# A change to a kernel

A Trainium2 kernel in raw Bass. Each change is traced through the code before it is run; then its result is given, and at the end why.

## The inputs

The reference program's inputs, by name, type and shape:

~~~text
x: float32 [256, 1024]
src: int32 [8192]
dst: int32 [8192]
L0_gnn_W_hh: float32 [2048, 1024]
L0_gnn_b_hh: float32 [1024]
L0_gnn_W_oo: float32 [2048, 1024]
L0_gnn_b_oo: float32 [1024]
L0_gnn_W_ho: float32 [2048, 1024]
L0_gnn_b_ho: float32 [1024]
L0_gnn_W_a: float32 [1024, 1]
L0_gnn_b_a: float32 [1]
L0_gnn_W_hn: float32 [2048, 1024]
L0_gnn_b_hn: float32 [1024]
L0_gnn_W_on: float32 [2048, 1024]
L0_gnn_b_on: float32 [1024]
L0_ffn_hasher_w: float32 [32, 1024]
L0_ffn_keys: float32 [256, 32]
L0_ffn_values_down: float32 [256, 1024, 32]
L0_ffn_values_up: float32 [256, 32, 1024]
L0_ffn_scale: float32 [1]
~~~

## The kernel

This version passes the check below. Parts that the changes do not touch are left out, as marked.

~~~python
from contextlib import ExitStack
import concourse.bass as bass
from concourse import mybir
from concourse.alu_op_type import AluOpType as ALU
F32 = mybir.dt.float32
F32R = mybir.dt.float32r
BF16 = mybir.dt.bfloat16
F16 = mybir.dt.float16
I32 = mybir.dt.int32
U32 = mybir.dt.uint32
ACT = mybir.ActivationFunctionType
RMAX = bass.bass_isa.ReduceOp.max
P = 128
N = 256
NT = N // P
D = 1024
C = D // P
HALF = 512
NH = 64
PADN = N + 2 * NH
PADZ = N + NH
E = 8192
ET = E // P
HEAD = 6
FIRST_TILE = [0, 1, HEAD]
JT = ET - HEAD
NBK = 16
WN = JT + NBK
COLS = HEAD + WN
CHUNK = 4
REGS = 8
ROW = 80
CHUNKS = (JT + CHUNK - 1) // CHUNK
STACK_BASE = (64, 0, 128, 192)
STACK_HI = (0, 64, 0, 64)
STACK_BLOCK = (1, 0, 2, 3)
PART = 16
XP = 256
PD = 32
TOPK = 4
GX = 16
NG = XP // GX
UNIT = 4096
WUNITS = 20
SLOT_W = WUNITS // 2
LAST = SLOT_W + NG
EPS = 1e-5
NEVER = -3.0e38
BLOCKS = GX * PD // P
def gnn_ffn(nc, x, src, dst, W_hh, b_hh, W_oo, b_oo, W_ho, b_ho, W_a, b_a, W_hn, b_hn, W_on, b_on,
            hasher_w, keys, values_down, values_up, scale, out):
    ctx = ExitStack()
    with ctx:
        def sb(name, shape, dt=F32, where=ctx):
            return where.enter_context(nc.sbuf_tensor(name, shape, dt))
        def sem(name):
            return ctx.enter_context(nc.semaphore(name))
# ... lines 58 to 69 left out
        iota = sb("iota", [P, N])
        iota16 = sb("iota16", [P, N], F16)
        node = sb("node", [P, 2])
        block_pos = sb("block_pos", [P, 4])
# ... lines 74 to 86 left out
        segmax = sb("segmax", [P, N])
        segall = sb("segall", [P, N])
# ... lines 89 to 93 left out
        idx_col = sb("idx_col", [P, 2, ET])
# ... lines 95 to 119 left out
            tab_src = sb("tab_src", [P, 4, D], F32R, edge)
# ... lines 121 to 151 left out
        with ExitStack() as late:
            pT = sb("pT", [P, NT, N], F32, late)
            rden = sb("rden", [P, N], F32, late)
            with ExitStack() as pairs:
                head_src = sb("head_src", [P, HEAD, N], F16, pairs)
                head_dst = sb("head_dst", [P, 2, 2, N], F16, pairs)
                oh_dst = sb("oh_dst", [P, 2, WN, NH], F16, pairs)
            junk2 = oh_dst[:, 0, 0:16, :].bitcast(BF16).rearrange("p (s k) n -> p s (k n)", s=4)
            zT_hi = sb("zT_hi", [P, C, PADZ], F32R, late)
            zT_lo = sb("zT_lo", [P, C, PADZ], F32R, late)
        hT_sb = sb("hT_sb", [PD, N])
        top = sb("top", [P, NT, 8])
        topi = sb("topi", [P, NT, 8], U32)
        topf = sb("topf", [P, NT, 8])
        tope = sb("tope", [P, NT, 8])
        tsum = sb("tsum", [P, NT, 2])
        route = sb("route", [P, NT, XP])
        act_g = sb("act_g", [P, NT, GX * PD])
        gw = sb("gw", [P, NT, GX * PD])
        gT_hi = sb("gT_hi", [P, BLOCKS, N], F32R)
        gT_lo = sb("gT_lo", [P, BLOCKS, N], F32R)
        ps = ctx.enter_context(nc.psum_tensor("ps", [P, 8 * HALF], F32))
        def bank(b, n=1):
            return ps[:, b * HALF:(b + n) * HALF]
        def pairs_hl(b):
            return bank(4 + b)[0:NH, :].rearrange("p (k a n) -> p k a n", k=4, a=2)
        turned_cn = [[bank(4 * k + 2 * t, 2).rearrange("p (c n) -> p c n", c=C) for t in range(NT)]
                     for k in range(2)]
        high_cn = bank(4, 4).rearrange("p (c n) -> p c n", c=C)
        x_loaded = [sem(f"x_loaded{t}") for t in range(NT)]
        idx_loaded = sem("idx_loaded")
        small_loaded = sem("small_loaded")
        edge_loaded = sem("edge_loaded")
        first_batch = sem("first_batch")
        batch_loaded = sem("batch_loaded")
        loaded = [sem(f"loaded{s}") for s in range(2)]
        loaded_late = [sem(f"loaded_late{s}") for s in range(2)]
        hi_ready = [sem(f"hi_ready{s}") for s in range(2)]
        lo_ready = [sem(f"lo_ready{s}") for s in range(2)]
        used = [sem(f"used{s}") for s in range(2)]
        consts = sem("consts")
        pool_chain = sem("pool_chain")
        chain = sem("chain")
        var_ready = sem("var_ready")
        root_ready = sem("root_ready")
        norm_ready = sem("norm_ready")
        nfhi_ready = sem("nfhi_ready")
        nflo_ready = sem("nflo_ready")
        turned = sem("turned")
        turned_hi = sem("turned_hi")
# ... lines 202 to 226 left out
        headsrc_ready = sem("headsrc_ready")
# ... lines 228 to 232 left out
        tabhi_ready = sem("tabhi_ready")
        tablo_ready = sem("tablo_ready")
        onehot_ready = sem("onehot_ready")
        gap_ready = sem("gap_ready")
        gathered = sem("gathered")
        pen_ready = sem("pen_ready")
        dot_done = sem("dot_done")
        seg_done = sem("seg_done")
        segall_ready = sem("segall_ready")
        peak_done = sem("peak_done")
# ... lines 243 to 275 left out
        def pair_of(i):
            return (2, 0, 1, 2, 0, 2)[i]
        def rows(w, half, quarter):
            v = w[half * D:(half + 1) * D, :].rearrange("(p c) n -> p c n", c=C)
            return v[:, 4 * quarter:4 * quarter + 4, :]
# ... lines 281 to 286 left out
        def half(t, s, j, down=False):
            if down:
                return t[:, s, :].rearrange("p (n k) -> p n k", n=GX)[:, :, j * 4 * PD:(j + 1) * 4 * PD]
            return t[:, s, j * UNIT // 2:(j + 1) * UNIT // 2]
        def tokens(t3, c, t):
            return t3[:, c, NH:NH + P] if t == 0 else t3[:, c, 4 * NH:PADN]
        def token_columns(k, t):
            if t == 1:
                return ((4 * NH, 0, P),)
            return ((NH, NH, NH), (2 * NH, 0, NH)) if k == 0 else ((2 * NH, 0, P),)
        block = ctx.enter_context(nc.Block())
        @block.sync
        def _(sp):
# ... lines 300 to 302 left out
            for u in range(WUNITS):
                s, n = u % 2, u // 2
                if u == 16:
                    sp.wait_ge(seg_done, COLS)
                    for t in range(NT):
                        sp.dma_start(xt[:, t, :], x_v[:, t, :]).then_inc(x_again, 16)
                    sp.dma_start(hash_w[:], hasher_w).then_inc(hash_loaded, 16)
                    sp.dma_start(keys_n[:], keys.rearrange("(t p) w -> p t w", p=P)).then_inc(hash_loaded, 16)
                for j, there in enumerate((loaded, loaded_late)):
                    if n:
                        sp.wait_ge(lo_ready[s], 2 * n - 1 + j)
                    two = raw[:, s, :].rearrange("p (c n) -> p c n", c=4)[:, 2 * j:2 * j + 2, :]
                    sp.dma_start(two, unit_source[u][:, 2 * j:2 * j + 2, :]).then_inc(there[s], 16)
                if u == 1:
# ... lines 317 to 321 left out
                    sp.dma_start(wa_b, W_a.rearrange("n a -> (n a)").partition_broadcast(P)).then_inc(edge_loaded, 16)
            sp.wait_ge(lo_ready[0], 2 * SLOT_W)
            sp.dma_start(raw_down, down_v[:, 0:GX, :]).then_inc(loaded[0], 16)
            with sp.Fori(0, NG - 1) as g:
                sp.wait_ge(lo_ready[0], 2 * g + 2 * (SLOT_W + 1))
                sp.dma_start(raw_down, down_v[:, bass.ds((g + 1) * GX, GX), :]).then_inc(loaded[0], 16)
                sp.wait_ge(lo_ready[1], 2 * g + 2 * SLOT_W)
                sp.dma_start(raw_up[1], up_v[:, bass.ds(g * BLOCKS, BLOCKS), :]).then_inc(loaded[1], 16)
            sp.wait_ge(lo_ready[0], 2 * LAST)
            sp.dma_start(raw_up[0], up_v[:, (NG - 1) * BLOCKS:NG * BLOCKS, :]).then_inc(loaded[0], 16)
            out_v = out.rearrange("(t p) n -> p t n", p=P)
# ... lines 333 to 338 left out
        def _(pool):
# ... lines 340 to 343 left out
            def constant(ins):
                made[0] += 1
                ins.then_inc(consts, 1)
                pool.wait_ge(consts, made[0])
            nc.gpsimd.memset(ident[:], 0.0).then_inc(pool_chain, 1)
            nc.gpsimd.memset(sel_ones[:], 1.0).then_inc(pool_chain, 1)
            pool.wait_ge(pool_chain, 2)
            constant(nc.gpsimd.affine_select(out=ident[:], in_=ident[:], compare_op=ALU.not_equal, fill=1.0,
                                             base=0, pattern=[[-1, P]], channel_multiplier=1))
# ... lines 353 to 374 left out
            constant(nc.gpsimd.tensor_copy(ident16[:], ident[:]))
            constant(nc.gpsimd.memset(ones16[:], 1.0))
            constant(nc.gpsimd.affine_select(out=below16[:], in_=ones16[:], compare_op=ALU.is_gt, fill=0.0,
                                             base=0, pattern=[[1, P]], channel_multiplier=-1))
            def head_destinations(i):
                if i >= 3:
                    pool.wait_ge(gathered, i - 1)
                for b in range(4):
                    last = nc.gpsimd.tensor_scalar(ohx[:, i % 2, 4 + b, :], idx_b[:, 1, i * P:(i + 1) * P],
                                                   block_pos[:, b:b + 1], None, ALU.is_equal)
                last.then_inc(headdst_pool, 1)
            pool.wait_ge(batch_loaded, 32)
            head_destinations(1)
            head_destinations(2)
            pool.wait_ge(sorted_ready, 1)
            for n in range(CHUNKS):
                if n >= 2:
                    pool.wait_ge(permuted, n - 1)
                if 1 <= n <= HEAD - 3:
                    head_destinations(n + 2)
                for j in range(CHUNK * n, min(CHUNK * n + CHUNK, JT)):
                    last = nc.gpsimd.tensor_scalar(chunk_row[:, n % 2, j % CHUNK, :], iota16[:, 0:P], keep[:, 3, j:j + 1],
                                                   None, ALU.is_equal)
                last.then_inc(row_ready, 1)
            pool.wait_ge(decoded, 1)
            pool.wait_ge(gathered, HEAD)
            for w in range(WN):
                nc.gpsimd.tensor_scalar(same[:, w % 2, :], iota16[:, 1:NH + 1], slot_idx[:, 1, w:w + 1], None,
                                        ALU.is_equal).then_inc(win_same, 1)
                nc.gpsimd.tensor_scalar(oh_src[:, w, :], iota16[:, 1:NH + 1], slot_idx[:, 0, w:w + 1], None,
                                        ALU.is_equal).then_inc(win_src, 1)
                pool.wait_ge(win_same, w + 1)
                nc.gpsimd.tensor_scalar(pen[:, w, :], same[:, w % 2, :], 1.0, -NEVER,
                                        ALU.subtract, ALU.mult).then_inc(win_pen, 1)
            def pool_lo(s, n, parts=(0, 1), down=False):
                for j in parts:
                    pool.wait_ge(hi_ready[s], 2 * n + j + 1)
                    nc.gpsimd.tensor_tensor(half(wlo, s, j, down), half(raw, s, j, down),
                                            half(whi, s, j, down).bitcast(F32), ALU.subtract)\
                        .then_inc(lo_ready[s], 1)
            pool.wait_ge(seg_done, COLS)
            nc.gpsimd.partition_all_reduce(segall[:], segmax[:], P, RMAX).then_inc(segall_ready, 1)
            for i in range(HEAD):
                nc.gpsimd.tensor_scalar(head_src[:, i, :], iota16[:], idx_col[:, 0, i:i + 1], None,
                                        ALU.is_equal).then_inc(headsrc_ready, 1)
            nc.gpsimd.memset(ones[:], 1.0).then_inc(pool_chain, 1)
            pool.wait_ge(paired, 1)
            nc.gpsimd.memset(zT_hi[:, :, NH:2 * NH].bitcast(F32), 0.0).then_inc(z_zeroed, 1)
            nc.gpsimd.memset(zT_lo[:, :, NH:2 * NH].bitcast(F32), 0.0).then_inc(z_zeroed, 1)
            pool_lo(0, SLOT_W, down=True)
            pool_lo(0, SLOT_W + 1, parts=(0,), down=True)
        @block.scalar
        def _(act):
            for a, ends in enumerate((src, dst)):
                act.dma_start(idx_b[:, a, 0:P], ends[0:P].partition_broadcast(P)).then_inc(first_batch, 16)
            act.dma_start(idx_rows[:, 0, :], src.rearrange("(t p) -> t p", p=P)).then_inc(idx_loaded, 16)
            act.dma_start(idx_rows[:, 1, :], dst.rearrange("(t p) -> t p", p=P)).then_inc(idx_loaded, 16)
            def root(k, first, last):
                act.wait_ge(var_ready, k)
                nc.scalar.activation(ln[:, 1, first:last], ln[:, 0, first:last], ACT.Sqrt).then_inc(root_ready, 1)
            def turn_hi(k):
                for t in range(NT):
                    act.wait_ge(turned, NT * k + t + 1)
                    for to, at, w in token_columns(k, t):
                        last = nc.scalar.activation(nT_hi[:, :, to:to + w], turned_cn[k][t][:, :, at:at + w], ACT.Copy)
                    last.then_inc(turned_hi, 1)
            def hi(s, n, first=False, down=False, other=False, parts=(0, 1)):
                for j in parts:
                    act.wait_ge(loaded_late[s] if j and n < SLOT_W else loaded[s], 16 * n + 16)
                    if not first:
                        act.wait_ge(used[s], 2 * n + (0 if other else j - 1))
                    nc.scalar.activation(half(whi, s, j, down), half(raw, s, j, down), ACT.Copy)\
                        .then_inc(hi_ready[s], 1)
# ... lines 448 to 463 left out
            def table_hi(k, h):
                for t in range(NT):
                    if t == 0:
                        act.wait_ge(table_done, 2 * (k - 1) + h + 1)
                    else:
                        act.wait_ge(used[1], 4 * k + 2 * h + 2)
                    act.wait_ge(gathered, FIRST_TILE[k])
                    if k == 1 and h == 1:
                        act.wait_ge(sorted_ready, 1)
# ... lines 473 to 476 left out
            def rank_rows():
                act.wait_ge(ranked, 1)
                for k in range(2):
                    last = nc.scalar.activation(place[:, 8 * k:8 * k + 8, :].rearrange("p k j -> p (k j)"),
                                                bank(6 + k)[:, 0:8 * JT], ACT.Copy)
                nc.scalar.activation(total[:], bank(7)[:, HALF - NBK:HALF], ACT.Copy).then_inc(rank_out, 1)
# ... lines 483 to 492 left out
            for i in range(WN // 2):
# ... lines 494 to 496 left out
                else:
                    act.wait_ge(seg_done, HEAD)
                nc.scalar.activation(gap, bank(i % 2), ACT.Abs, bias=rel_neg[:, 0:1]).then_inc(gap_ready, 1)
                act.wait_ge(gap_ready, i + 1)
                if i >= 2:
                    act.wait_ge(gathered, HEAD + 2 * i - 2)
                nc.scalar.activation(ring[:, i % 2, :, :].rearrange("p n e -> p (n e)"), gap, ACT.Relu,
                                     bias=1.0, scale=-1.0).then_inc(onehot_ready, 1)
# ... lines 505 to 537 left out
            def silu(g):
                act.wait_ge(used[0], 2 * g + 2 * (SLOT_W + 1))
                nc.scalar.activation(act_g[:].rearrange("p t n -> p (t n)"), d_cols, ACT.Silu)\
                    .then_inc(silu_ready, 1)
            def gT_hi_part(g, to=gT_hi):
                act.wait_ge(gT_done, g + 1)
                nc.scalar.activation(to[:].rearrange("p b n -> p (b n)"), t_cols, ACT.Copy)\
                    .then_inc(gThi_ready, 1)
# ... lines 546 to 559 left out
        def _(dve):
            links = [0]
            def link(ins):
                links[0] += 1
                ins.then_inc(chain, 1)
                dve.wait_ge(chain, links[0])
            def lo(s, n, down=False, parts=(0, 1)):
                for j in parts:
                    dve.wait_ge(hi_ready[s], 2 * n + (j + 1))
                    nc.vector.tensor_tensor(half(wlo, s, j, down), half(raw, s, j, down),
                                            half(whi, s, j, down).bitcast(F32), ALU.subtract)\
                        .then_inc(lo_ready[s], 1)
            def layer_norm(k, tiles, meanwhile=None):
                for t in tiles:
                    if k == 1:
# ... lines 575 to 595 left out
                for t in tiles:
                    nc.vector.tensor_scalar(nf[:, t, :], xt[:, t, :], mv[:, t, 0:1], ln[:, 4, t:t + 1],
                                            ALU.subtract, ALU.mult).then_inc(norm_ready, 1)
            def turn_lo(k):
                for t in range(NT):
                    dve.wait_ge(turned_hi, NT * k + t + 1)
                    for to, at, w in token_columns(k, t):
                        last = nc.vector.tensor_tensor(nT_lo[:, :, to:to + w], turned_cn[k][t][:, :, at:at + w],
                                                       nT_hi[:, :, to:to + w].bitcast(F32), ALU.subtract)
                    last.then_inc(turned_lo, 1)
            def pick():
                dve.wait_ge(consts, 6)
                dve.wait_ge(first_batch, 32)
                for a in range(2):
                    for j, number in enumerate((row_no[:, 0:1], node[:, 1:2])):
                        last = nc.vector.tensor_scalar(head_pick[:, j * N + a * P:j * N + (a + 1) * P], idx_b[:, a, 0:P],
                                                       number, None, ALU.is_equal)
                last.then_inc(picker_ready, 1)
# ... lines 614 to 628 left out
            def head_onehot(i):
                dve.wait_ge(batch_loaded, 32)
                if i >= 3:
                    dve.wait_ge(gathered, i - 1)
                for b in range(4):
                    last = nc.vector.tensor_scalar(ohx[:, i % 2, b, :], idx_b[:, 0, i * P:(i + 1) * P],
                                                   block_pos[:, b:b + 1], None, ALU.is_equal)
                last.then_inc(head_ready, 1)
# ... lines 637 to 650 left out
            def bucket_counts():
                dve.wait_ge(counted, 1)
                link(nc.vector.tensor_copy(count16[:], bank(7)[0:JT, HALF - 2 * NBK:HALF - NBK]))
                nc.vector.tensor_tensor(earlier[:], count16[:].unsqueeze(2).to_broadcast([JT, NBK, JT]),
                                        below16[0:JT, 0:JT].unsqueeze(1).to_broadcast([JT, NBK, JT]), ALU.mult)\
                    .then_inc(counts_ready, 1)
# ... lines 657 to 677 left out
            def window_rows():
# ... lines 679 to 693 left out
                nc.vector.scalar_tensor_tensor(out=win_row[:, 3, 0:WN], in0=kind, scalar=float(N),
                                               in1=win_row[:, 2, 0:WN], op0=ALU.mult, op1=ALU.add).then_inc(pair_column, 1)
                dve.wait_ge(pair_column, 1)
                nc.vector.tensor_scalar(win_row[:, 3, 0:WN], win_row[:, 3, 0:WN], 2.0, None, ALU.mult).then_inc(windows_ready, 1)
            def chunk_columns(n):
                dve.wait_ge(sorted_ready, 1)
# ... lines 700 to 706 left out
                nc.vector.tensor_tensor(equal, iota16[:, 0:WN].unsqueeze(1).to_broadcast([P, count, WN]),
                                        keep[:, 2, some].unsqueeze(2).to_broadcast([P, count, WN]),
                                        ALU.is_equal).then_inc(equal_ready, 1)
                dve.wait_ge(equal_ready, n + 1)
                for a in range(2):
# ... lines 712 to 714 left out
            def decode():
                dve.wait_ge(permuted, CHUNKS)
                values = bank(6)[:, 0:2 * WN].rearrange("p (a w) -> p a w", a=2)
                nc.vector.tensor_copy(slot_idx16[:], values)
                nc.vector.tensor_copy(slot_idx[:], values).then_inc(decoded, 1)
# ... lines 720 to 726 left out
            dve.wait_ge(smallT, 1)
            nc.vector.tensor_copy(idx_col[:].rearrange("p a t -> p (a t)"), bank(6)[:, 0:2 * ET]).then_inc(small_ready, 1)
            lo(0, 2)
            def table_lo(k, h):
                tab = (tab_src, tab_dst)[h]
                for q in range(4):
                    at, b = STACK_HI[q], STACK_BLOCK[q]
                    dve.wait_ge(tabhi_ready, 8 * (k - 1) + 4 * h + q + 1)
                    nc.vector.tensor_tensor(tab[NH - at:P - at, b, :], bank(4 * h + 2 * (q // 2), 2)[at:at + NH, :],
                                            tab[at:at + NH, b, :].bitcast(F32), ALU.subtract).then_inc(tablo_ready, 1)
            def dot(i, q):
                dve.wait_ge(gathered, i + 1)
                nc.vector.scalar_tensor_tensor(out=bank(q, 2), in0=bank(q, 2), scalar=0.0, in1=wa_b[:],
                                               op0=ALU.max, op1=ALU.mult,
                                               accum_out=logit[:, i:i + 1]).then_inc(dot_done, 1)
            def edge_tile(i, q):
                dot(i, 2 * q)
                if i:
                    dve.wait_ge(seg_done, i)
                nc.vector.tensor_scalar(pen_head[:], iota[:], idx_col[:, 1, i:i + 1], NEVER,
                                        ALU.not_equal, ALU.mult).then_inc(pen_ready, 1)
                dve.wait_ge(pen_ready, i + 1)
                dve.wait_ge(dot_done, i + 1)
                nc.vector.scalar_tensor_tensor(out=segmax[:], in0=pen_head[:], scalar=logit[:, i:i + 1],
                                               in1=segmax[:], op0=ALU.add, op1=ALU.max).then_inc(seg_done, 1)
            dve.wait_ge(edge_loaded, 32)
            dve.wait_ge(small_ready, 1)
# ... lines 754 to 767 left out
            for i in range(1, HEAD):
# ... lines 769 to 771 left out
                chunk_columns(i + 1)
            lo(1, 4)
            for n in range(HEAD + 1, HEAD + 5):
                chunk_columns(n)
            lo(0, 5)
            for n in range(HEAD + 5, CHUNKS):
                chunk_columns(n)
            decode()
            table_lo(2, 0)
            lo(1, 5)
            window_rows()
            lo(0, 6)
            table_lo(2, 1)
            def block_columns(g):
                some = slice(g * REGS, min((g + 1) * REGS, WN))
                return nc.values_load_multi_w_load_instructions(
                    win_row[0:1, 2, some], engines=[dve.engine], min_val=0, max_val=3 * NH,
                    skip_runtime_bounds_check_because="three comparisons with 0 or 1 as result, times 64")[1]
            def window_peak(w, at):
                dve.wait_ge(win_pen, w + 1)
                dve.wait_ge(dot_done, HEAD + w + 1)
                dve.wait_ge(seg_done, HEAD + w)
                some = segmax[:, bass.ds(at, NH)]
                nc.vector.scalar_tensor_tensor(out=some, in0=pen[:, w, :], scalar=logit[:, HEAD + w:HEAD + w + 1],
                                               in1=some, op0=ALU.add, op1=ALU.max).then_inc(seg_done, 1)
            dve.wait_ge(windows_ready, 1)
            for w in range(WN):
                dot(HEAD + w, 2 + 2 * (w % 3))
                if w == 24:
                    lo(1, 6)
                if w:
                    window_peak(w - 1, at)
                if w % REGS == 0:
                    columns = block_columns(w // REGS)
                at = columns[w % REGS]
            window_peak(WN - 1, at)
            dve.wait_ge(seg_done, COLS)
            link(nc.vector.tensor_scalar(logit[:], logit[:], ba_b[:, 0:1], None, ALU.add))
            dve.wait_ge(segall_ready, 1)
            for i in range(HEAD):
                if i >= 4:
                    dve.wait_ge(peak_done, i - 3)
                nc.vector.scalar_tensor_tensor(out=junk2[:, i % 4, :], in0=iota[:], scalar=idx_col[:, 1, i:i + 1],
                                               in1=segall[:], op0=ALU.is_equal, op1=ALU.mult,
                                               accum_out=peak[:, i:i + 1]).then_inc(peak_done, 1)
            for w in range(WN):
                if w % REGS == 0:
                    columns = block_columns(w // REGS)
                if w in (24, 56):
                    lo(w // 56, 7)
                dve.wait_ge(peak_done, HEAD + w - 3)
                nc.vector.scalar_tensor_tensor(out=junk2[:, (HEAD + w) % 4, 0:NH], in0=iota[:, 1:NH + 1],
                                               scalar=slot_idx[:, 1, w:w + 1],
                                               in1=segall[:, bass.ds(columns[w % REGS], NH)], op0=ALU.is_equal,
                                               op1=ALU.mult, accum_out=peak[:, HEAD + w:HEAD + w + 1]).then_inc(peak_done, 1)
            dve.wait_ge(peak_done, COLS)
            link(nc.vector.tensor_scalar(peak[:], peak[:], ba_b[:, 0:1], None, ALU.add))
            nc.vector.tensor_tensor(peak[:], logit[:], peak[:], ALU.subtract).then_inc(diff_ready, 1)
            dve.wait_ge(ex_ready, 2)
            link(nc.vector.tensor_copy(ex_hi[:], ex_16[:]))
            nc.vector.tensor_tensor(ex_lo[:], ex[:], ex_hi[:], ALU.subtract).then_inc(ex_split, 1)
            dve.wait_ge(ex_split, 1)
            for i in range(HEAD):
                if i >= 2:
                    dve.wait_ge(head_paired, i - 1)
                for part, e in enumerate((ex_hi, ex_lo)):
                    last = nc.vector.tensor_scalar(head_dst[:, i % 2, part, :], iota16[:], idx_col[:, 1, i:i + 1],
                                                   e[:, i:i + 1], ALU.is_equal, ALU.mult)
                last.then_inc(headdst_ready, 1)
                if i == 1:
                    for n in range((WN + PART - 1) // PART):
                        some = slice(n * PART, min((n + 1) * PART, WN))
                        cols = slice(HEAD + some.start, HEAD + some.stop)
                        for part, e in enumerate((ex_hi, ex_lo)):
                            last = nc.vector.scalar_tensor_tensor(
                                out=oh_dst[:, part, some, :], in0=pen[:, some, :], scalar=0.0,
                                in1=e[:, cols].unsqueeze(2).to_broadcast([P, some.stop - some.start, NH]),
                                op0=ALU.is_equal, op1=ALU.mult)
                        last.then_inc(oh_ready, 1)
            for b in range(4):
                dve.wait_ge(pT_hi, b + 1)
                o = pT[(b % 2) * NH:(b % 2) * NH + NH, b // 2, :].rearrange("p (k n) -> p k n", k=4)
                nc.vector.tensor_tensor(o, pairs_hl(b)[:, :, 1, :], o, ALU.add).then_inc(pT_ready, 1)
            dve.wait_ge(den_ready, 1)
            link(nc.vector.tensor_scalar(rden[:], bank(6)[:, 0:N], 1e-30, None, ALU.max))
            link(nc.vector.reciprocal(rden[:], rden[:]))
            for t in range(NT):
                last = nc.vector.tensor_tensor(pT[:, t, :], pT[:, t, :], rden[:], ALU.mult)
            last.then_inc(pTn_ready, 1)
            dve.wait_ge(hash_turned, 1)
            nc.vector.tensor_copy(hashT[:].rearrange("p c w -> p (c w)"), bank(7)[:, 0:C * PD])
            nc.vector.tensor_copy(keysT[:], bank(7)[0:PD, XP:2 * XP]).then_inc(hash_ready, 1)
            lo(0, 8)
            dve.wait_ge(zhi_ready, 1)
            nc.vector.tensor_tensor(zT_lo[:, :, 0:NH], high_cn[:, :, 0:NH], zT_hi[:, :, 0:NH].bitcast(F32),
                                    ALU.subtract)
            nc.vector.tensor_tensor(zT_lo[:, :, 2 * NH:PADZ], high_cn[:, :, NH:N],
                                    zT_hi[:, :, 2 * NH:PADZ].bitcast(F32), ALU.subtract).then_inc(zlo_ready, 1)
            lo(1, 8)
            lo(0, 9)
            lo(1, 9)
            dve.wait_ge(x_again, 16 * NT)
            for t in range(NT):
# ... lines 875 to 907 left out
            def weigh(g):
                dve.wait_ge(silu_ready, g + 1)
                for t in range(NT):
                    w = route[:, t, bass.ds(g * GX, GX)].unsqueeze(2).to_broadcast([P, GX, PD])
                    last = nc.vector.tensor_tensor(gw[:, t, :].rearrange("p (n w) -> p n w", n=GX),
                                                   act_g[:, t, :].rearrange("p (n w) -> p n w", n=GX), w, ALU.mult)
                last.then_inc(gw_ready, 1)
            def gT_lo_part(g, to=gT_lo, part_hi=gT_hi):
                dve.wait_ge(gThi_ready, g + 1)
                nc.vector.tensor_tensor(to[:].rearrange("p b n -> p (b n)"), bank(6, 2),
                                        part_hi[:].rearrange("p b n -> p (b n)").bitcast(F32), ALU.subtract)\
                    .then_inc(gTlo_ready, 1)
            weigh(0)
            dve.wait_ge(lo_ready[0], 2 * (SLOT_W + 1) + 1)
            lo(0, SLOT_W + 1, down=True, parts=(1,))
            for t in range(NT):
# ... lines 924 to 934 left out
            for n in range(2 * NT):
                t, cols = n // 2, slice((n % 2) * HALF, (n % 2 + 1) * HALF)
                dve.wait_ge(summed, n + 1)
                nc.vector.scalar_tensor_tensor(out=xt[:, t, cols], in0=bank(n), scalar=scale_b[:, 0:1],
                                               in1=xt[:, t, cols], op0=ALU.mult, op1=ALU.add).then_inc(out_ready, 1)
        @block.tensor
        def _(pe):
            def transpose(o, i):
                k = i.shape[0]
                return nc.tensor.transpose(o, i, ident[0:k, 0:k])
            def turn(k):
                for t in range(NT):
                    pe.wait_ge(norm_ready, k * NT + t + 1)
                    for c in range(C):
                        last = transpose(turned_cn[k][t][:, c, :],
                                         nf[:, t, :].rearrange("p (q c) -> p c q", c=C)[:, c, :])
                    last.then_inc(turned, 1)
# ... lines 952 to 966 left out
            def three(o, a_hi, a_lo, b_hi, b_lo, start, stop):
                nc.tensor.matmul(o, a_hi, b_hi, start=start, stop=False)
                nc.tensor.matmul(o, a_lo, b_hi, start=False, stop=False)
                return nc.tensor.matmul(o, a_hi, b_lo, start=False, stop=stop)
            def add_bias(o, rows, g, start=True, stop=False):
                cols = slice(g * HALF, (g + 1) * HALF)
                nc.tensor.matmul(o, rows, bias_hi[:, cols], start=start, stop=False)
                return nc.tensor.matmul(o, rows, bias_lo[:, cols], start=False, stop=stop)
            w_hi = [whi[:, s, :].rearrange("p (c n) -> p c n", c=4) for s in range(2)]
            w_lo = [wlo[:, s, :].rearrange("p (c n) -> p c n", c=4) for s in range(2)]
            def window_values(k, g, most):
                some = slice(g * REGS, min((g + 1) * REGS, WN))
                return nc.values_load_multi_w_load_instructions(
                    win_row[0:1, k, some], engines=[pe.engine], min_val=0, max_val=most,
                    skip_runtime_bounds_check_because="a count of 0 to 3 of comparisons, times a constant")[1]
            def gather(q, hot, a, b):
                for h in range(2):
                    nc.tensor.matmul(bank(q + h), hot[:, 0, :], src_rows[:, bass.ds(a + h * HALF, HALF)],
                                     start=True, stop=False)
                    last = nc.tensor.matmul(bank(q + h), hot[:, 1, :], dst_rows[:, bass.ds(b + h * HALF, HALF)],
                                            start=False, stop=True)
                last.then_inc(gathered, 1)
            def gather_head(i):
                q, oh = 2 * pair_of(i), ohx[:, i % 2, :, :]
                for side, tab in enumerate((tab_src, tab_dst)):
                    for n, b in enumerate(STACK_BLOCK):
                        if i == 1:
                            pe.wait_ge(tablo_ready, 4 * side + n + 1)
                        for h in range(2):
                            last = nc.tensor.matmul(bank(q + h), oh[:, 4 * side + b, :],
                                                    tab[:, b, h * HALF:(h + 1) * HALF],
                                                    start=side == 0 and n == 0, stop=side == 1 and n == 3)
                last.then_inc(gathered, 1)
            def count_buckets():
                pe.wait_ge(bucket_ready, 1)
                for k in range(NBK):
                    last = nc.tensor.matmul(bank(7)[0:JT, HALF - 2 * NBK + k:HALF - 2 * NBK + k + 1],
                                            in_bucket[:, k, :], ones16[:, 0:1], start=True, stop=True)
                last.then_inc(counted, 1)
            def rank_edges():
                pe.wait_ge(counts_ready, 1)
                nc.tensor.matmul(bank(7)[:, HALF - NBK:HALF], ones16[0:JT, :], count16[:], start=True, stop=True)
                for k in range(2):
                    some = slice(8 * k, 8 * k + 8)
                    o = bank(6 + k)[:, 0:8 * JT]
                    nc.tensor.matmul(o, below16[:], in_bucket[:, some, :].rearrange("p k j -> p (k j)"),
                                     start=True, stop=False)
                    last = nc.tensor.matmul(o, ones16[0:JT, :], earlier[:, some, :].rearrange("p k j -> p (k j)"),
                                            start=False, stop=True)
                last.then_inc(ranked, 1)
            def permute(n):
                pe.wait_ge(row_ready, n + 1)
                pe.wait_ge(col_ready, n + 1)
                for j in range(CHUNK * n, min(CHUNK * n + CHUNK, JT)):
                    last = nc.tensor.matmul(bank(6)[:, 0:2 * WN], chunk_row[:, n % 2, j % CHUNK, :],
                                            chunk_col[:, n % 2, j % CHUNK, :], start=j == 0, stop=j == JT - 1)
                last.then_inc(permuted, 1)
            def spread(i):
                if i >= 2:
                    pe.wait_ge(gap_ready, i - 1)
                for n in range(4):
                    w, a = 2 * i + n // 2, n % 2
                    last = nc.tensor.matmul(bank(i % 2)[:, n * P:(n + 1) * P],
                                            slot_idx16[:, a, w:w + 1].to_broadcast([P, P]), ident16[:],
                                            start=True, stop=True)
                last.then_inc(bcast_done, 1)
            def between(k, h, c):
                if k == 1 and h == 0 and c == 3:
                    count_buckets()
                if k == 1 and h == 0 and c == 6:
                    rank_edges()
                if k == 2 and h == 0:
                    permute(HEAD - 1 + c)
                if k == 2 and h == 1 and c == C // 2 - 1:
                    pe.wait_ge(tablo_ready, 12)
                    pe.wait_ge(decoded, 1)
                    spread(0)
                    spread(1)
            def project(k, h):
# ... lines 1046 to 1049 left out
                def add(c, t):
                    s, cc = c // 4, c % 4
                    for g in range(2):
                        last = three(bank(4 * h + 2 * t + g), tokens(nT_hi, c, t), tokens(nT_lo, c, t),
                                     w_hi[s][:, cc, g * HALF:(g + 1) * HALF],
                                     w_lo[s][:, cc, g * HALF:(g + 1) * HALF],
                                     start=h == 0 and c == 0, stop=c == C - 1)
                    return last
                def ready(c):
                    if c % 2 == 0:
                        pe.wait_ge(lo_ready[c // 4], 2 * (2 * k + h) + (c % 4) // 2 + 1)
                together = C if h == 0 else C // 2
                for c in range(together):
# ... lines 1063 to 1080 left out
            for h in range(2):
                for s in range(2):
                    if h == 0:
                        pe.wait_ge(featlo_ready, s + 1)
                    for cc in range(4):
                        if cc % 2 == 0:
                            pe.wait_ge(lo_ready[s], 2 * h + cc // 2 + 1)
                        c = 4 * s + cc
                        for g in range(2):
# ... lines 1090 to 1101 left out
            for g in range(2):
                last = add_bias(bank(4 + g), sel[:, 0, :], g, start=False, stop=True)
            last.then_inc(gathered, 1)
            pe.wait_ge(turned_lo, NT)
            pe.wait_ge(small_ready, 1)
# ... lines 1107 to 1139 left out
            def node_bias(t):
                first = (3 * P + NH, 4 * P)[t]
                for g in range(2):
                    add_bias(bank(2 * t + g), sel_cols[:, first:first + P], g)
            pe.wait_ge(gap_ready, WN // 2)
            node_bias(0)
            def new_nodes(aT_hi, aT_lo, columns, u, first_kind, stop=False, parts=(0, 1)):
                s = u % 2
                tiles = tuple(enumerate(columns[:1] if first_kind else columns[1:]))
                def add(t, at, j):
                    for c in (4 * s + 2 * j, 4 * s + 2 * j + 1):
                        for g in range(2):
                            last = three(bank(2 * t + g), aT_hi[:, c, at:at + P], aT_lo[:, c, at:at + P],
                                         w_hi[s][:, c % 4, g * HALF:(g + 1) * HALF],
                                         w_lo[s][:, c % 4, g * HALF:(g + 1) * HALF],
                                         start=False, stop=stop and c == C - 1)
                    return last
                if stop:
                    for t, at in tiles:
                        for j in parts:
                            if t == 0:
                                pe.wait_ge(lo_ready[s], 2 * (u // 2) + j + 1)
                            last = add(t, at, j)
                            if t == 1:
                                last.then_inc(used[s], 1)
                        if t == 0:
                            last.then_inc(nodes_done, 1)
                    return
                for j in parts:
                    pe.wait_ge(lo_ready[s], 2 * (u // 2) + j + 1)
                    for t, at in tiles:
                        last = add(t, at, j)
                    last.then_inc(used[s], 1)
            own = (2 * NH, 0, 4 * NH)
            messages = (0, NH, 3 * NH)
            new_nodes(nT_hi, nT_lo, own, 12, True)
            new_nodes(nT_hi, nT_lo, own, 13, True)
            pe.wait_ge(dot_done, COLS)
            node_bias(1)
            new_nodes(nT_hi, nT_lo, own, 14, False)
            new_nodes(nT_hi, nT_lo, own, 15, False, parts=(0,))
            for b in range(4):
                nc.tensor.matmul(bank(4 + b), sel[0:1, 1, :], sel_cols[0:1, P:P + HALF], start=True, stop=False)
            def pair_head(i):
                pe.wait_ge(headsrc_ready, i + 1)
                pe.wait_ge(headdst_ready, i + 1)
                for b in range(4):
                    last = nc.tensor.matmul(pairs_hl(b), head_src[:, i, b * NH:(b + 1) * NH],
                                            head_dst[:, i % 2, :, :].rearrange("p a (k n) -> p k a n", k=4),
                                            start=False, stop=False)
                last.then_inc(head_paired, 1)
            def pair_windows(n):
                pe.wait_ge(oh_ready, n * REGS // PART + 1)
                columns = window_values(3, n, 6 * N + 6 * NH)
                for w in range(n * REGS, min((n + 1) * REGS, WN)):
                    last = nc.tensor.matmul(bank(4, 4)[0:NH, bass.ds(columns[w % REGS], 2 * NH)], oh_src[:, w, :],
                                            oh_dst[:, :, w, :], start=False, stop=False)
                return last
            pe.wait_ge(win_src, WN)
            for i in range(2):
                pair_head(i)
            for n in range((WN + REGS - 1) // REGS):
                pair_windows(n)
            for i in range(2, HEAD):
# ... lines 1204 to 1247 left out
            def down(g):
                for c in range(C):
                    if c % 4 == 0:
                        pe.wait_ge(lo_ready[0], 2 * g + (2 * SLOT_W + c // 4 + 1))
                    for t in range(NT):
                        cols = slice((2 + 2 * t) * NH, (4 + 2 * t) * NH)
                        last = three(bank(4 + t), nT_hi[:, c, cols], nT_lo[:, c, cols],
                                     down_hi[:, c, :, :], down_lo[:, c, :, :], start=c == 0, stop=c == C - 1)
                    if c % 4 == 3:
                        last.then_inc(used[0], 1)
            def turn_group(g):
                pe.wait_ge(gw_ready, g + 1)
                for b in range(BLOCKS):
                    for t in range(NT):
                        last = transpose(ps[:, 6 * HALF + b * N + t * P:6 * HALF + b * N + (t + 1) * P],
                                         gw[:, t, b * P:(b + 1) * P])
                last.then_inc(gT_done, 1)
            def up_block(s, b, t, h, aT_hi, aT_lo, stop=False):
                return three(bank(2 * t + h), aT_hi[:, b, t * P:(t + 1) * P], aT_lo[:, b, t * P:(t + 1) * P],
                             w_hi[s][:, b, h * HALF:(h + 1) * HALF], w_lo[s][:, b, h * HALF:(h + 1) * HALF],
                             start=False, stop=stop)
            def up(g, part):
                pe.wait_ge(lo_ready[1], 2 * g + (2 * SLOT_W + part + 1))
                for b in (2 * part, 2 * part + 1):
                    for t in range(NT):
                        for h in range(2):
                            last = up_block(1, b, t, h, gT_hi, gT_lo)
                last.then_inc(used[1], 1)
# ... lines 1276 to 1293 left out
            pe.wait_ge(gTlo_ready, NG)
            pe.wait_ge(lo_ready[0], 2 * LAST + 2)
            for t in range(NT):
                for h in range(2):
# ... lines 1298 to 1300 left out
_INS = ['x', 'src', 'dst', 'L0_gnn_W_hh', 'L0_gnn_b_hh', 'L0_gnn_W_oo', 'L0_gnn_b_oo', 'L0_gnn_W_ho', 'L0_gnn_b_ho',
        'L0_gnn_W_a', 'L0_gnn_b_a', 'L0_gnn_W_hn', 'L0_gnn_b_hn', 'L0_gnn_W_on', 'L0_gnn_b_on', 'L0_ffn_hasher_w',
        'L0_ffn_keys', 'L0_ffn_values_down', 'L0_ffn_values_up', 'L0_ffn_scale']
def kernel(**inputs):
# ... lines 1305 to 1310 left out
    for name in _INS:
        a = _np.ascontiguousarray(inputs[name])
        arrays[f"in_{name}_dram"] = a
        args.append(nc.dram_tensor(f"in_{name}_dram", a.shape, _mybir.dt.from_np(a.dtype), kind="ExternalInput").ap())
    out = nc.dram_tensor("out_0_dram", (N, D), _mybir.dt.float32, kind="ExternalOutput").ap()
# ... lines 1316 to 1319 left out
~~~

## The check

Each version is built for the chip and then run in the instruction-level simulator with its race detector on. The run must end, and the outputs must be finite and agree with the reference within bounds. A version can fail by a data race, a semaphore race, a deadlock, NaN or inf, wrong values, a read of memory that it has not written, or a refusal by the build. The simulator fills memory that was never written with NaN and refuses most reads of bytes that still belong to an earlier tile.

## Change 1, to the kernel above

~~~diff
--- before.py
+++ after.py
@@ -28,7 +28,7 @@
 WN = JT + NBK
 COLS = HEAD + WN
 CHUNK = 4
-REGS = 8
+REGS = 16
 ROW = 80
 CHUNKS = (JT + CHUNK - 1) // CHUNK
 STACK_BASE = (64, 0, 128, 192)
@@ -177,6 +177,7 @@
             return bank(4 + b)[0:NH, :].rearrange("p (k a n) -> p k a n", k=4, a=2)
         turned_cn = [[bank(4 * k + 2 * t, 2).rearrange("p (c n) -> p c n", c=C) for t in range(NT)]
                      for k in range(2)]
+        peaks_of = bank(7)[:, 0:N]
         high_cn = bank(4, 4).rearrange("p (c n) -> p c n", c=C)
         x_loaded = [sem(f"x_loaded{t}") for t in range(NT)]
         idx_loaded = sem("idx_loaded")
@@ -412,12 +413,14 @@
                     nc.gpsimd.tensor_tensor(half(wlo, s, j, down), half(raw, s, j, down),
                                             half(whi, s, j, down).bitcast(F32), ALU.subtract)\
                         .then_inc(lo_ready[s], 1)
-            pool.wait_ge(seg_done, COLS)
-            nc.gpsimd.partition_all_reduce(segall[:], segmax[:], P, RMAX).then_inc(segall_ready, 1)
             for i in range(HEAD):
                 nc.gpsimd.tensor_scalar(head_src[:, i, :], iota16[:], idx_col[:, 0, i:i + 1], None,
                                         ALU.is_equal).then_inc(headsrc_ready, 1)
             nc.gpsimd.memset(ones[:], 1.0).then_inc(pool_chain, 1)
+            pool.wait_ge(seg_done, COLS)
+            nc.gpsimd.partition_all_reduce(segall[:], segmax[:], P, RMAX).then_inc(segall_ready, 1)
+            pool_lo(0, 7)
+            pool_lo(1, 7, parts=(0,))
             pool.wait_ge(paired, 1)
             nc.gpsimd.memset(zT_hi[:, :, NH:2 * NH].bitcast(F32), 0.0).then_inc(z_zeroed, 1)
             nc.gpsimd.memset(zT_lo[:, :, NH:2 * NH].bitcast(F32), 0.0).then_inc(z_zeroed, 1)
@@ -808,21 +811,20 @@
             dve.wait_ge(seg_done, COLS)
             link(nc.vector.tensor_scalar(logit[:], logit[:], ba_b[:, 0:1], None, ALU.add))
             dve.wait_ge(segall_ready, 1)
+            link(nc.vector.tensor_copy(peaks_of, segall[:]))
             for i in range(HEAD):
                 if i >= 4:
                     dve.wait_ge(peak_done, i - 3)
                 nc.vector.scalar_tensor_tensor(out=junk2[:, i % 4, :], in0=iota[:], scalar=idx_col[:, 1, i:i + 1],
-                                               in1=segall[:], op0=ALU.is_equal, op1=ALU.mult,
+                                               in1=peaks_of, op0=ALU.is_equal, op1=ALU.mult,
                                                accum_out=peak[:, i:i + 1]).then_inc(peak_done, 1)
             for w in range(WN):
                 if w % REGS == 0:
                     columns = block_columns(w // REGS)
-                if w in (24, 56):
-                    lo(w // 56, 7)
                 dve.wait_ge(peak_done, HEAD + w - 3)
                 nc.vector.scalar_tensor_tensor(out=junk2[:, (HEAD + w) % 4, 0:NH], in0=iota[:, 1:NH + 1],
                                                scalar=slot_idx[:, 1, w:w + 1],
-                                               in1=segall[:, bass.ds(columns[w % REGS], NH)], op0=ALU.is_equal,
+                                               in1=peaks_of[:, bass.ds(columns[w % REGS], NH)], op0=ALU.is_equal,
                                                op1=ALU.mult, accum_out=peak[:, HEAD + w:HEAD + w + 1]).then_inc(peak_done, 1)
             dve.wait_ge(peak_done, COLS)
             link(nc.vector.tensor_scalar(peak[:], peak[:], ba_b[:, 0:1], None, ALU.add))
@@ -848,6 +850,8 @@
                                 in1=e[:, cols].unsqueeze(2).to_broadcast([P, some.stop - some.start, NH]),
                                 op0=ALU.is_equal, op1=ALU.mult)
                         last.then_inc(oh_ready, 1)
+            dve.wait_ge(lo_ready[1], 2 * 7 + 1)
+            lo(1, 7, parts=(1,))
             for b in range(4):
                 dve.wait_ge(pT_hi, b + 1)
                 o = pT[(b % 2) * NH:(b % 2) * NH + NH, b // 2, :].rearrange("p (k n) -> p k n", k=4)
@@ -1178,6 +1182,7 @@
             node_bias(1)
             new_nodes(nT_hi, nT_lo, own, 14, False)
             new_nodes(nT_hi, nT_lo, own, 15, False, parts=(0,))
+            pe.wait_ge(peak_done, COLS)
             for b in range(4):
                 nc.tensor.matmul(bank(4 + b), sel[0:1, 1, :], sel_cols[0:1, P:P + HALF], start=True, stop=False)
             def pair_head(i):
~~~

### Trace

1. The diff, hunk by hunk.
- `REGS` goes from 8 to 16. It sets the register loads in `block_columns`, `window_values` and `pair_windows`.
- New view `peaks_of = bank(7)[:, 0:N]`: PSUM bank 7, columns 0..255, fp32.
- Pool: the `head_src` loop and the `ones` memset move ahead of `wait_ge(seg_done, COLS)`. `pool_lo(0, 7)` and `pool_lo(1, 7, parts=(0,))` follow the all-reduce. These touch `wlo`, `raw`, `whi`, `hi_ready` and `lo_ready`.
- DVE: `segall` is copied to `peaks_of`. Both peak loops read `peaks_of`. `lo(0, 7)` and `lo(1, 7)` leave the window loop.
- DVE: a wait `lo_ready[1] >= 15` and `lo(1, 7, parts=(1,))` come after the `head_dst` loop.
- PE: `wait_ge(peak_done, COLS)` comes before the four zeroing matmuls on banks 4..7.

2. Constants: JT = 58, WN = 74, COLS = 80. Unit u has s = u % 2 and n = u // 2, so unit 14 is slot 0, n = 7 and unit 15 is slot 1, n = 7.

3. REGS = 16, indices. `block_columns` gives slices 0:16, 16:32, ..., 64:74, so five groups, the last with 10 values. At w = 73, `columns[9]` exists. In the first window loop `at` is used by `window_peak(w - 1, at)` before the reload at w = 16, so the old value is consumed first.
`pair_windows(n)` for n = 0..4 waits `oh_ready >= n * 16 // 16 + 1` = 1..5. DVE posts (74 + 15) // 16 = 5 increments, and part n covers windows 16n onward. These match.
Does the register file hold 16 values per load? The Trainium skill does not say. `window_values` probably loads two sets for `gather`, and the lines that call it there are left out, so this stays an open risk.

4. Is the Pool reorder safe? The `head_src` writes lose `wait_ge(seg_done, COLS)`. `head_src` and `ones` may be allocated over bytes freed from the `edge` scope, `head_src` because `pairs` is a later scope.
The waits that remain before them include `decoded >= 1`, `gathered >= HEAD`, `sorted_ready`, `permuted >= CHUNKS - 2`, and `win_same`. `head_src` comes after `pT` (2048 B) and `rden` (1024 B), so it takes bytes 3072..6144 of the scope. Which `edge` tensor lies there depends on the left-out lines 95 to 119 and 121 to 151. If it is `tab_src`, the window gathers still read it at that time. `src_rows` is not defined in the printed lines, so this cannot be decided and remains a possible race.
The read of `idx_col` follows `small_ready` on DVE, which precedes `sorted_ready` and `decode`. Pool has waited on both, so that read is ordered.

5. Bank 7: who uses it before the copy? The window gathers pair with `dot(HEAD + w, 2 + 2 * (w % 3))`, which gives banks 2-3, 4-5 and 6-7. The last use of 6-7 is w = 71.
`dot` waits `gathered >= i + 1` and then rewrites the banks on DVE. `window_peak(73)` waits `dot_done >= 80`, so every dot has completed before `link(tensor_copy(peaks_of, ...))`. The copy also waits `segall_ready >= 1`.
In this period PE runs `node_bias` and `new_nodes` into `bank(2 * t + g)` with t <= 1, which is banks 0..3. Bank 7 is free for DVE.

6. Legality. The copy writes fp32 into PSUM from DVE. The Trainium skill, "PSUM — Partial Sum Buffer", allows DVE 4-byte writes and at most one tensor input from PSUM. In both peak loops `in0=iota` is SBUF and only `in1` is PSUM.
The offset `columns` has `max_val=3 * NH` = 192, and 192 + 64 = 256 fits in `peaks_of`. `link` orders the copy before the reads. A register-held offset on a PSUM read has not been used by DVE before in this kernel, so it is a small build risk.

7. The next PE write to bank 7 is the zeroing matmul with `start=True`. The new `pe.wait_ge(peak_done, COLS)` needs 6 + 74 = 80 increments, one per reader of `peaks_of`. All reads are complete before the write. DVE reaches 80 without needing anything from PE past this point, since its only waits are `segall_ready` and its own `peak_done`.

8. `lo_ready[0]`. DVE's `lo(0, 6)` brings it to 14. Pool's `pool_lo(0, 7)` waits `hi_ready[0] >= 15`, then 16, and increments to 15 and 16.
Is Pool's increment ordered after DVE's 14th? Pool has waited `seg_done >= 80`, which DVE produced long after `lo(0, 6)`. In addition, `hi(0, 7)` waits `used[0] >= 13`, which needs PE's `new_nodes(12)` part 0 (`lo_ready[0] >= 13`). It also waits `loaded[0] >= 128`, whose DMA waited `lo_ready[0] >= 13`. Part 1 waits on a DMA behind `>= 14`.
Both Pool increments come from one engine and write different halves. The Trainium skill, "GPSIMD Engine Reference", warns that cores are not barriered between instructions, but each core takes its share of instruction N before N+1, and completion needs all eight. So 15 belongs to part 0.
DVE's `lo(0, 8)` waits `hi_ready[0] >= 17`. That follows the DMA of unit 16, issued after `lo_ready[0] >= 15`. Part 0 of n = 8 could then post 16 ahead of Pool's part 1? `hi(0, 8)` part 0 also waits `used[0] >= 15`, which only needs `lo_ready[0] >= 15`. However, DVE reaches `lo(0, 8)` only after `pT_hi`, which is behind PE's `new_nodes(14)` wait `lo_ready[0] >= 16`. That wait can only be met by Pool, which closes the question.

9. `lo_ready[1]`. `lo(1, 6)` at w = 24 gives 14, and Pool's part 0 gives 15. DVE waits `>= 15`, then `hi_ready[1] >= 16`, and posts 16. The explicit wait orders the two increments. PE's `new_nodes(15, parts=(0,))` needs only 15.

10. Deadlock? Pool's waits need ACT's `hi(0, 7)` and `hi(1, 7)`. In the old code DVE needed these before `diff_ready`, so ACT issues them ahead of its exponentials. Their `used` waits need units 12 and 13 on PE, which depend on n = 6 only.
DVE's late part 1 comes after the `head_dst` loop, which waits `head_paired` up to 4. PE must not need `lo_ready[1] >= 16` before `pair_head(3)`. `pair_head(0)` and `pair_head(1)` are printed ahead of it. The body of the loop `for i in range(2, HEAD)` and the place of unit 15 part 1 are in left-out lines 1204 to 1247.
SP's DMA of unit 17 part 1 waits `lo_ready[1] >= 16` and only starts later.

11. Weighing. The printed lines show no certain fault. The riskiest new access that can be traced is the DVE copy into bank 7 and its reads. These are closed by `dot_done >= 80` before, and by `pe.wait_ge(peak_done, COLS)` after. The open points rest on unseen lines: first the early `head_src` writes over possibly reused bytes, then register pressure from `REGS = 16`, then the position of unit 15 part 1 on PE. The version is forecast to pass.

Verdict before the run: it passes the check (chance of passing: 57 in 100).

### Result

The version failed with a data race.

~~~text
RaceCondition: Single-core race (core 0)
WRITE(head_src) without proper synchronization with prior op READ(tab_src) which is DVE instruction #175, but this WRITE is only synchronized with DVE instructions through #172.
Prior Instruction I-1514 : DVE TensorTensor wait:S[tabhi_ready]>=11 out=[dt.float32r@tab_src_set+264192:[[4096, 64], [1, 1024]]] in=[dt.float32@ps_set+1024:[[4096, 64], [1, 1024]], dt.float32@tab_src_set+2048:[[4096, 64], [1, 1024]]] op=AluOpType.subtract  update:S[tablo_ready]++1
Current Instruction I-645 :  PL TensorScalarPtr out=[dt.float16@head_src_set:[[1536, 128], [1, 256]]] in=[dt.float16@iota16_set:[[256, 128], [1, 256]], dt.float32@idx_col_set:[[128, 128], [1, 1]]] op0=AluOpType.is_equal reverse0=False op1=AluOpType.bypass reverse1=False apply_transpose=False is_tensor_scalar_addr=False is_scalar_tensor_tensor=False is_tensor_tensor_scan=False negate_second_output=False  update:S[headsrc_ready]++1
~~~

## Trying a fix

Step 4 found it: Pool's first `head_src` write (I-645) overlays `tab_src`, which DVE #175, `table_lo(2, 0)` with q = 2 (8 + 2 + 1 = 11), still reads; Pool is ordered through #172 only. The loop and `ones` need `seg_done >= COLS` first; the reduction moves with that wait.

~~~diff
--- before.py
+++ after.py
@@ -414,10 +414,10 @@
                                             half(whi, s, j, down).bitcast(F32), ALU.subtract)\
                         .then_inc(lo_ready[s], 1)
+            pool.wait_ge(seg_done, COLS)
+            nc.gpsimd.partition_all_reduce(segall[:], segmax[:], P, RMAX).then_inc(segall_ready, 1)
             for i in range(HEAD):
                 nc.gpsimd.tensor_scalar(head_src[:, i, :], iota16[:], idx_col[:, 0, i:i + 1], None,
                                         ALU.is_equal).then_inc(headsrc_ready, 1)
             nc.gpsimd.memset(ones[:], 1.0).then_inc(pool_chain, 1)
-            pool.wait_ge(seg_done, COLS)
-            nc.gpsimd.partition_all_reduce(segall[:], segmax[:], P, RMAX).then_inc(segall_ready, 1)
             pool_lo(0, 7)
             pool_lo(1, 7, parts=(0,))
~~~

The last `seg_done` increment comes after all of DVE's `table_lo` work and every `dot`, and each `dot` waits for its gather, so the readers of the reused bytes are finished before `head_src` is written. The Pool order up to the `ones` memset is that of the passing kernel. The main remaining risk is a deadlock hidden so far: PE may need the late `lo(1, 7, parts=(1,))` in left-out lines before it reaches `pair_head(3)`. Chance of passing: 77 in 100.

The patched version passed the check.

The run confirms that the race is gone and that no deadlock was hidden; the patched version was not run on a chip. The patch cures the fault and gives up the overlap: all `head_src` writes and the `ones` memset again follow the reduction. "Step 4 found it" is too strong, since step 4 said "this cannot be decided". The run shows that `seg_done >= COLS` is enough for the loop, not that no earlier wait would do. No run tested the memset's move alone, and `ones`' placement is not printed.

## Why change 1 failed

The rule comes from the Trainium skill, "Trainium Architecture — The Big Picture": engines order only through semaphores, and unsynchronised access to the same memory is a real hazard. A chip is therefore exposed too. Before the change, `pool.wait_ge(seg_done, COLS)` stood ahead of the `head_src` loop, so every write of the one-hot rows came after DVE's last `window_peak`.

The trace in hindsight. Step 4 saw the dropped wait and even named `tab_src`, then stopped: "`src_rows` is not defined in the printed lines, so this cannot be decided". It weighed only the gathers as late users of the table. The printed DVE order is `decode()` then `table_lo(2, 0)`, and `table_lo` names `tab_src` directly. Pool's latest remaining wait on DVE, `decoded >= 1`, can be met before DVE has finished with that `edge` tensor. The allocation lines that fix the overlap are left out, and the message supplies it. The printed lines do show that `decoded >= 1` does not order Pool after `table_lo(2, 0)`.

Step 11 then called the bank 7 copy the riskiest new access that can be traced and forecast a pass with this point open. It listed the early `head_src` writes first among the open points, but an unguarded first write into a reused scope should have decided the forecast.

The counts in steps 2, 3, 5, 8 and 9 recount correctly. Step 7 omits DVE's own `chain` waits, which changes nothing. The other open points, `REGS = 16` and the late `lo(1, 7, parts=(1,))`, remain in the patched version, which passes.

To carry over. When the first write of a tensor from a later allocation scope moves above a wait in raw Bass, compare the waits it keeps with the last use, on each engine, of the earlier scope's tensors. A use on another engine that none of these waits and no barrier covers, directly or through a further engine, races with the write if the bytes overlap.
